# A change to a kernel

A Trainium2 kernel in raw Bass. Each change is traced through the code before it is run; then its result is given, and at the end why.

## The inputs

From the reference program:

~~~python
kernel_name = 'mk_gnn_preln_d1_gnn_r8_5a7bb6'
~~~

The reference program's inputs, by name, type and shape:

~~~text
x: float32 [12500, 16]
src: int32 [400000]
dst: int32 [400000]
edge_attr_8: float32 [400000, 8]
L0_gnn_edge_w: float32 [3, 8, 256]
L0_gnn_edge_b: float32 [3, 256]
L0_gnn_root_w: float32 [3, 16, 16]
L0_gnn_root_b: float32 [3, 16]
L0_gnn_bn_gamma: float32 [2, 16]
L0_gnn_bn_beta: float32 [2, 16]
L0_gnn_pred_w: float32 [16, 16]
L0_gnn_pred_b: float32 [16]
~~~

## The kernel

This version passes the check below. Parts that the changes do not touch are left out, as marked.

~~~python
from contextlib import ExitStack
import concourse.bass as bass
from concourse import mybir
P = 128
ALU = mybir.AluOpType
ACT = mybir.ActivationFunctionType
AX_X = mybir.AxisListType.X
F32 = mybir.dt.float32
F32R = mybir.dt.float32r
I16 = mybir.dt.int16
I32 = mybir.dt.int32
U8 = mybir.dt.uint8
TILES = 25
PICKED = 9
FETCHED = TILES - PICKED
FOLD = 4
FOLD_BITS = 2
BANKS = 4
SLOTS = 5
PAIR = 2
CUT = 14
ROUNDS = 4
QUAD = 4
PARTS = (slice(0, 5), slice(5, 9))
HALF = 5
KEYS = 3
TURNS = 3
WIN = 112
NODE_P = 125
ROOM = 4
SUB = 4
EPS = 1e-5
CREDIT = SLOTS
def gnn_kernel(nc, x, src, dst, edge_attr, edge_w, edge_b, root_w, root_b, gamma, beta, pred_w, pred_b, out):
    N, D = x.shape
    E, F = edge_attr.shape
    L = edge_w.shape[0]
    FD = F * D
    GE = P * TILES
    G = E // GE
    BODIES = G // SLOTS
    PER = N // NODE_P
    CHUNKS = PER // SUB
    CN = NODE_P * SUB
    WINDOWS = -(-N // WIN)
    assert E == G * GE and G == BODIES * SLOTS and FD == P and D * (F + 1) <= 512
    assert N == NODE_P * PER and PER == CHUNKS * SUB and CHUNKS % SLOTS == 0 and CN <= 512
    FINE = -(-N // (P * FOLD))
    SELW = FINE * D
    assert SELW <= 512
    table = nc.dram_tensor("node_table", [N, D], F32, kind="Internal").ap()
    keys = nc.dram_tensor("edge_keys", [G * PICKED, P], I16, kind="Internal").ap()
    def parts(a, tail=""):
        v = a.rearrange(f"(g e) {tail} -> g e {tail}", g=G)
        return [w.rearrange(f"g (p j) {tail} -> g p j {tail}", p=P)
                for w in (v[:, 0:P * FETCHED], v[:, P * FETCHED:GE])]
# ... lines 57 to 60 left out
    with ExitStack() as ctx:
        def sb(name, shape, dt=F32):
            return ctx.enter_context(nc.sbuf_tensor(name, shape, dt))
        def ps(name, shape):
            return ctx.enter_context(nc.psum_tensor(name, shape, F32))
        def sem(name):
            return ctx.enter_context(nc.semaphore(name))
        idx = [sb(f"idx{u}", [P, FETCHED], I32) for u in range(SLOTS)]
        ea = [sb(f"ea{u}", [P, TILES, F]) for u in range(SLOTS)]
        WIDTH = D + FD
        CUTS, WHOLES = CUT * WIDTH, (TILES - CUT) * WIDTH
        ROUND = CUTS // ROUNDS
        assert CUT <= FETCHED and CUTS % ROUNDS == 0 and ROUND <= 512
        xbig = sb("xbig", [P, CUTS + PAIR * WHOLES])
        xs = xbig[:, 0:CUTS].rearrange("p (a b) -> p a b", b=WIDTH)
        xw = [xbig[:, CUTS + i * WHOLES:CUTS + (i + 1) * WHOLES].rearrange("p (a b) -> p a b", b=WIDTH)
              for i in range(PAIR)]
        x_far = xbig[:, 0:CUTS + WHOLES].rearrange("p (a b) -> p a b", b=WIDTH)
        hot = [sb(f"hot{i}", [P, TILES, WIN], F32R) for i in range(PAIR)]
        cut_room = sb("cut_room", [P, CUTS])
        xcut = cut_room[:]
        assert ROOM * SUB * NODE_P <= CUTS
        xparts = sb("xparts", [P, 2, CUT, WIDTH], F32R)
        xg = [sb(f"xg{u}", [P, TILES, D]) for u in range(SLOTS)]
        key_all = sb("key_all", [P, KEYS, PICKED, P], I16)
# ... lines 86 to 88 left out
        distance = [sb(f"distance{i}", [P, HALF, P], mybir.dt.bfloat16) for i in range(FOLD)]
# ... lines 90 to 94 left out
        NODES = FOLD * SELW
        nodes_raw, nodes_cut = (xbig[:, i * NODES:(i + 1) * NODES].rearrange("p (k f d) -> p k f d", k=FOLD, d=D)
                                for i in range(2))
        dst_rel = sb("dst_rel", [P, G, TILES], I16)
        base_i = sb("base_i", [P, G], I32)
        far_i = sb("far_i", [P, 1], I32)
        GP = G * PICKED
        USED = max(PER * D, NODES)
# ... lines 103 to 146 left out
        far_a = sb("far_a", [P, 1])
        ln_m = sb("ln_m", [NODE_P, PER])
        ln_v = sb("ln_v", [NODE_P, PER])
        ln_r = sb("ln_r", [NODE_P, PER])
        bn_s = sb("bn_s", [D, CHUNKS, 6])
        bn_m = sb("bn_m", [D, 2])
        bn_d = sb("bn_d", [D, 1])
        bn_r = sb("bn_r", [D, 1])
        bn_a = sb("bn_a", [D, 1])
        bn_t = sb("bn_t", [D, 1])
        bn_b = sb("bn_b", [D, 1])
        bn_diag = sb("bn_diag", [D, 2 * D])
        far_idx = sb("far_idx", [P, TILES], I32)
        far_ea = sb("far_ea", [P, TILES, F])
        far_rel = sb("far_rel", [P, TILES])
        far_col = sb("far_col", [P, 1])
        far_col_i = sb("far_col_i", [P, 1], I32)
        bank = [ps(f"bank{i}", [P, 512]) for i in range(8)]
        QUADS = -(-G // QUAD)
        assert QUAD * WIN <= 512
        p_z = bank[0][0:WIN, 0:D + FD]
        p_agg = bank[2][0:D, 0:QUAD * WIN].rearrange("d (q w) -> d q w", w=WIN)
        p_parts = bank[0][0:WIN, 0:2 * (D + FD)]
        Z_T = 2 * (D + FD)
        assert Z_T + 2 * WIN <= 512
        p_zT, p_zxT = bank[0][:, Z_T:Z_T + WIN], bank[0][0:D, Z_T + WIN:Z_T + 2 * WIN]
        p_cut = bank[1][:, 0:ROUND]
        p_sel = [bank[3 + i][:, 0:SELW] for i in range(BANKS)]
        p_t = [bank[i][0:NODE_P, 0:SUB * D].rearrange("p (m d) -> p m d", d=D) for i in range(TURNS)]
        WIDE = TILES * F
        assert PAIR * WIDE + WIN <= 512
        p_ea = [bank[7][:, i * WIDE:(i + 1) * WIDE].rearrange("p (j f) -> p j f", f=F) for i in range(PAIR)]
# ... lines 179 to 182 left out
        s_dst = sem("dst_loaded")
# ... lines 184 to 206 left out
        s_gath = [sem(f"gathered{u}") for u in range(SLOTS)]
# ... lines 208 to 216 left out
        s_nodes = sem("nodes_split")
        s_dist = sem("distances_ready")
        s_low = sem("low_onehot_ready")
        s_pick = sem("tile_picked")
        s_taken = sem("pick_taken")
        s_mask = sem("masks_ready")
        s_xg = sem("picks_summed")
        s_xc = sem("rows_copied")
        s_ea = sem("features_in_psum")
        s_col = sem("columns_in_psum")
        s_hot = sem("onehot_ready")
        s_prod = sem("products_ready")
        s_seg = sem("segments_summed")
        s_cut = sem("products_cut")
        s_upper = sem("upper_parts_set")
        s_round = sem("upper_round_in_psum")
        s_first_prod = sem("split_products_ready")
        s_lower = sem("lower_parts_set")
        s_zl = sem("lower_sums_copied")
        s_z = sem("sums_joined")
        s_T = sem("sums_transposed")
        s_zT = sem("transposed_copied")
        s_mm = sem("messages_ready")
        s_add = sem("messages_added")
        s_x = sem("x_loaded")
# ... lines 242 to 246 left out
        s_fprod = sem("far_products_ready")
        s_fv = sem("far_vector_step")
        s_fhot = sem("far_onehot_ready")
# ... lines 250 to 254 left out
        s_fadd = sem("far_messages_added")
        block = ctx.enter_context(nc.Block())
        def chunk_of(c):
            return agg[:, 0:N].rearrange("d (p m) -> d m p", m=PER)[:, bass.ds(c * SUB, SUB), :]
        def bodies(eng):
            for b in range(BODIES):
                yield b, b == 0, b == BODIES - 1
        def node_chunks(eng, n0):
            for c in range(CHUNKS):
                yield c, c % SLOTS, n0 + c
        def quad_of(layer, g):
            return layer * QUADS + g // QUAD
        def ends_quad(g):
            return g % QUAD == QUAD - 1 or g == G - 1
        def apart(eng):
            eng.sem_inc(s_mark, 1)
        FAR = WINDOWS - 1
        def farthest(eng):
            eng.wait_ge(s_flag, 1)
            return eng.value_load(far_i[0:1, 0:1], min_val=0, max_val=N)
        @block.sync
        def _(sp):
            sp.dma_start(x_nm, x.rearrange("(p m) d -> p m d", m=PER)).then_inc(s_x, 16)
            sp.dma_start(w_all[:], edge_w.rearrange("l f (i o) -> (f i) l o", o=D)).then_inc(s_const, 16)
            sp.dma_start(eb_all[:], edge_b.rearrange("l (i o) -> i l o", o=D)).then_inc(s_const, 16)
# ... lines 280 to 283 left out
            sp.dma_start(pw[:], pred_w).then_inc(s_const, 16)
            sp.dma_start(pb[:], pred_b[None, :].to_broadcast([NODE_P, D])).then_inc(s_const, 16)
            def write_table(layer):
                sp.wait_ge(s_rows, layer + 1)
                sp.dma_start(table.rearrange("(p m) d -> p m d", m=PER), rows[:]).then_inc(s_table, 16)
                sp.wait_ge(s_table, layer * 16 + 16)
                sp.wait_ge(s_tail, layer + 1)
                whole = N // P
                by_block = table[0:whole * P, :].rearrange("(m p) d -> p m d", p=P)
                for k in range(FOLD):
                    count = len(range(k, whole, FOLD))
                    sp.dma_start(nodes_raw[:, k, 0:count, :], by_block[:, k::FOLD, :]).then_inc(s_nload, 16)
                sp.dma_start(nodes_raw[0:N - whole * P, whole % FOLD, whole // FOLD, :],
                             table[whole * P:N, :]).then_inc(s_nload, 16)
            def load_far(layer):
                with sp.Fori(0, G) as g:
                    n = layer * G + g
                    sp.wait_ge(s_fgo, n + 1)
                    for cols, of_src, of_ea in ((cols_f, src_f, ea_f), (cols_p, src_p, ea_p)):
                        sp.dma_start(far_idx[:, cols], of_src[bass.ds(g, 1), :, :]
                                     .rearrange("g p j -> (g p) j")).then_inc(s_fload, 16)
                        sp.dma_start(far_ea[:, cols, :], of_ea[bass.ds(g, 1), :, :, :]
                                     .rearrange("g p j f -> (g p) j f")).then_inc(s_fload, 16)
            def load_edges(layer, b, u):
                sp.wait_ge(s_prod, layer * G + b * SLOTS + (u + 1))
                g = bass.ds(b * SLOTS + u, 1)
                sp.dma_start(idx[u][:], src_f[g, :, :].rearrange("g p j -> (g p) j")).then_inc(s_idx[u], 16)
                sp.dma_start(ea[u][:, cols_f, :], ea_f[g, :, :, :]
                             .rearrange("g p j f -> (g p) j f")).then_inc(s_idx[u], 16)
                sp.dma_start(ea[u][:, cols_p, :], ea_p[g, :, :, :]
                             .rearrange("g p j f -> (g p) j f")).then_inc(s_idx[u], 16)
            def load_keys(layer, b, u):
                sp.wait_ge(s_keyd, 16)
                sp.wait_ge(s_low, (layer * G + b * SLOTS) * 2 + (2 * u + 2 * CREDIT - 2))
                sp.dma_start(
                    key[u % KEYS][:].rearrange("p t e -> p (t e)"),
                    keys[bass.ds((b * SLOTS + u) * PICKED, PICKED), :].rearrange("(a t) e -> a (t e)", a=1)
                    .to_broadcast([P, PICKED * P])).then_inc(s_key[u], 16)
            AHEAD = 2
            def load_others(layer):
                for u in range(AHEAD, SLOTS):
                    load_keys(layer, 0, u)
                for b in range(1, BODIES):
                    for u in range(SLOTS):
                        load_edges(layer, b, u)
                        load_keys(layer, b, u)
                far = farthest(sp)
                with sp.If(far > WIN - 1):
                    load_far(layer)
                sp.sem_inc(s_mark, 1)
# ... lines 334 to 352 left out
        def _(pool):
            pool.iota(col_i[:], [[1, P]], base=0, channel_multiplier=0).then_inc(s_iota, 1)
            pool.iota(row_i[:], [[0, 1]], base=0, channel_multiplier=1).then_inc(s_iota, 1)
            for k in range(FOLD):
                pool.iota(low_id_i[:, k:k + 1], [[0, 1]], base=k * P, channel_multiplier=1).then_inc(s_iota, 1)
            def gather_far(layer):
                with pool.Fori(0, G) as g:
                    pool.wait_ge(s_fload, (layer * G + g) * 64 + 64)
                    apart(pool)
                    for j in range(TILES):
                        pool.indirect_dma_start(
                            out=x_far[:, j, 0:D], out_offset=None, in_=table[:, :],
                            in_offset=bass.IndirectOffsetOnAxis(ap=far_idx[:, j:j + 1], axis=0),
                        ).then_inc(s_fgath, 16)
            def gather(layer):
                pool.wait_ge(s_table, layer * 16 + 16)
                apart(pool)
                for b in range(BODIES):
                    for u in range(SLOTS):
                        pool.wait_ge(s_idx[u], (layer * BODIES + b) * 48 + 48)
                        pool.wait_ge(s_seg, layer * G + b * SLOTS + (u + 1))
                        apart(pool)
                        for j in range(FETCHED):
                            pool.indirect_dma_start(
                                out=xg[u][:, j, :], out_offset=None, in_=table[:, :],
                                in_offset=bass.IndirectOffsetOnAxis(ap=idx[u][:, j:j + 1], axis=0),
                            ).then_inc(s_gath[u], 16)
                far = farthest(pool)
                with pool.If(far > WIN - 1):
                    gather_far(layer)
                pool.sem_inc(s_mark, 1)
            for layer in range(L):
                gather(layer)
        @block.vector
        def _(dve):
            steps = [0]
            def step(ins):
                steps[0] += 1
                ins.then_inc(s_v, 1)
                dve.wait_ge(s_v, steps[0])
# ... lines 393 to 397 left out
            def clear_tail():
                nc.vector.memset(nodes_raw[:, :, N // (P * FOLD):FINE, :], 0.0).then_inc(s_tail, 1)
# ... lines 400 to 410 left out
            nc.vector.tensor_copy(p_col, col[:, 0:WIN]).then_inc(s_col, 1)
            nc.vector.tensor_scalar(ident[:], col[:], row[:, 0:1], None, ALU.is_equal).then_inc(s_ident, 1)
            dve.wait_ge(s_x, 16)
            step(nc.vector.tensor_reduce(ln_m[:], x_nm, AX_X, ALU.add))
# ... lines 415 to 419 left out
            step(nc.vector.tensor_tensor(squares, rows[:], rows[:], ALU.mult))
            nc.vector.tensor_reduce(ln_v[:], squares, AX_X, ALU.add).then_inc(s_var, 1)
            dve.wait_ge(s_std, 1)
            step(nc.vector.reciprocal(ln_r[:], ln_v[:]))
            ln_rb = ln_r[:].unsqueeze(2).to_broadcast([NODE_P, PER, D])
            step(nc.vector.tensor_tensor(rows[:], rows[:], ln_rb, ALU.mult))
            clear_tail()
            nc.vector.tensor_scalar(rows[:], rows[:], 0.0, None, ALU.max).then_inc(s_rows, 1)
            dve.wait_ge(s_src, 16)
            step(nc.vector.tensor_scalar(src_int, src_pick, 7 + FOLD_BITS, None, ALU.logical_shift_right))
# ... lines 430 to 441 left out
            step(nc.vector.tensor_reduce(low_c[:], bank[0][0:G, 0:P], AX_X, ALU.min))
            nc.vector.tensor_scalar(low_d[:], ident[0:G, 0:G], low_c[:], None, ALU.mult).then_inc(s_base, 1)
            dve.wait_ge(s_baseT, 2)
            nc.vector.tensor_copy(base_i[:], bank[1][:, 0:G])
# ... lines 446 to 448 left out
            nc.vector.tensor_reduce(far_p[:], dst_rel[:].rearrange("p g j -> p (g j)"), AX_X,
                                    ALU.max).then_inc(s_base, 1)
            dve.wait_ge(s_baseT, 3)
            step(nc.vector.tensor_reduce(far_a[0:1, :], bank[0][0:1, 0:P], AX_X, ALU.max))
            nc.vector.tensor_copy(far_i[0:1, :], far_a[0:1, :]).then_inc(s_flag, 1)
            def set_weights(layer):
                nc.vector.tensor_copy(w_now[:], w_all[:, bass.ds(layer, 1), :].rearrange("p l o -> p (l o)"))
                nc.vector.tensor_copy(eb_now[:], eb_all[:, bass.ds(layer, 1), :].rearrange("p l o -> p (l o)"))
                nc.vector.tensor_copy(rw_now[:], rw_all[:, bass.ds(layer, 1), :].rearrange("p l o -> p (l o)")
                                      ).then_inc(s_w, 1)
            def root_sums(layer):
                for c, u, n in node_chunks(dve, layer * 2 * CHUNKS):
                    dve.wait_ge(s_root, n + (1 + CREDIT))
                    nc.vector.tensor_scalar(chunk_of(c), p_r[u % TURNS], rb_all[:, bass.ds(layer, 1)], None,
                                            ALU.add).then_inc(s_node, 1)
                dve.wait_ge(s_node, (layer * 2 + 1) * CHUNKS + CREDIT)
                apart(dve)
            def segments_far(layer):
                with dve.Fori(0, G) as g:
                    n = layer * G + g
                    done = n * (1 + 3 * FAR)
                    dve.sem_inc(s_fgo, 1)
                    nc.vector.tensor_copy(far_rel[:], dst_rel[:, bass.ds(g, 1), :].rearrange("p g j -> p (g j)"))
                    nc.vector.tensor_copy(far_col[:], low_a[:, bass.ds(g, 1)]).then_inc(s_fv, 1)
                    dve.wait_ge(s_fload, n * 64 + 64)
                    dve.wait_ge(s_fgath, n * (16 * TILES) + 16 * TILES)
                    products(x_far, x_far[:, :, 0:D], far_ea[:]).then_inc(s_fprod, 1)
                    with dve.Fori(0, FAR) as w:
                        m = n * FAR + w
                        dve.wait_ge(s_fv, done + w * 3 + 1)
                        nc.vector.tensor_scalar(far_rel[:], far_rel[:], -float(WIN), None, ALU.add).then_inc(s_fv, 1)
                        nc.vector.tensor_scalar(far_col[:], far_col[:], float(WIN), float(N), ALU.add,
                                                ALU.min).then_inc(s_fv, 1)
                        dve.wait_ge(s_fv, done + w * 3 + 3)
                        onehots(hot[0], far_rel[:]).then_inc(s_fhot, 1)
                        nc.vector.tensor_copy(far_col_i[:], far_col[:]).then_inc(s_fv, 1)
                        dve.wait_ge(s_fv, done + w * 3 + 4)
                        apart(dve)
                        base = dve.value_load(far_col_i[0:1, 0:1], min_val=0, max_val=N)
                        here = agg[:, bass.ds(base, WIN)]
                        dve.wait_ge(s_fmm, m + 1)
                        nc.vector.tensor_tensor(here, here, p_agg[:, 0, :], ALU.add).then_inc(s_fadd, 1)
                        dve.wait_ge(s_fadd, m + 1)
                        apart(dve)
            def onehots(buf, rel):
                return nc.vector.tensor_tensor(
                    buf[:], p_col.unsqueeze(1).to_broadcast([P, TILES, WIN]),
                    rel.unsqueeze(2).to_broadcast([P, TILES, WIN]), ALU.is_equal)
            def products(buf, rows_of, features):
                tiles = buf.shape[1]
                xj = rows_of.unsqueeze(2).to_broadcast([P, tiles, F, D])
                ef = features.unsqueeze(3).to_broadcast([P, tiles, F, D])
                return nc.vector.tensor_tensor(
                    buf[:, :, D:D + FD].rearrange("p j (f d) -> p j f d", d=D), xj, ef, ALU.mult)
            def split_nodes(layer):
                dve.wait_ge(s_keyd, 16)
                dve.wait_ge(s_nload, (layer + 1) * (16 * (FOLD + 1)))
                nc.vector.tensor_scalar(nodes_cut.bitcast(I32), nodes_raw.bitcast(I32), -(1 << 12), None,
                                        ALU.bitwise_and).then_inc(s_split, 1)
                dve.wait_ge(s_split, layer + 1)
                upper, lower = (nodes[i][:].rearrange("p k d f -> p k f d") for i in (1, 0))
                nc.vector.tensor_copy(upper, nodes_cut)
                nc.vector.tensor_tensor(lower, nodes_raw, nodes_cut, ALU.subtract).then_inc(s_nodes, 1)
                dve.wait_ge(s_nodes, layer + 1)
            def compare_targets(layer, b, u):
                k = layer * G + b * SLOTS + u
                dve.wait_ge(s_seg, k + CREDIT - 1)
                rel = dst_rel[:, bass.ds(b * SLOTS + u, 1), :].rearrange("p g j -> p (g j)")
                onehots(hot[k % PAIR], rel).then_inc(s_hot, 1)
            def set_masks(layer, b, u):
                k = layer * G + b * SLOTS + u
                g = b * SLOTS + u
                dve.wait_ge(s_taken, k * PICKED)
                nc.vector.tensor_tensor(
                    mask[k % PAIR][:], p_col[:, 0:FINE].unsqueeze(1).to_broadcast([P, PICKED, FINE]),
                    fine[:, g * PICKED:(g + 1) * PICKED].unsqueeze(2).to_broadcast([P, PICKED, FINE]),
                    ALU.is_equal).then_inc(s_mask, 1)
            def take_picks(layer, b, u, half, lower_of=None):
                k = layer * G + b * SLOTS + u
                t0, t1 = PARTS[half].start, PARTS[half].stop
                dve.wait_ge(s_mask, k + 1)
                dve.wait_ge(s_xg, k * 2 + half)
                for t in range(t0, t1):
                    dve.wait_ge(s_pick, k * PICKED + t + (1 + PICKED))
                    nc.vector.tensor_tensor(
                        spread[:, t - t0, :, :],
                        mask[k % PAIR][:, t, :].unsqueeze(1).to_broadcast([P, D, FINE]),
                        p_sel[t % BANKS].rearrange("p (d f) -> p d f", d=D), ALU.mult).then_inc(s_taken, 1)
                    if lower_of is not None and t < ROUNDS:
                        take_lower(lower_of, t)
                dve.wait_ge(s_taken, k * PICKED + (t1 + PICKED))
                nc.vector.tensor_reduce(xg[u % SLOTS][:, FETCHED + t0:FETCHED + t1, :],
                                        spread[:, 0:t1 - t0, :, :], AX_X, ALU.add).then_inc(s_xg, 1)
            def multiply_split(layer, b, u):
                k = layer * G + b * SLOTS + u
                body = layer * BODIES + b
                dve.wait_ge(s_ea, k + 1)
                dve.wait_ge(s_gath[u], body * (16 * FETCHED) + 16 * FETCHED)
                if k:
                    dve.wait_ge(s_lower, ROUNDS * k)
                products(xs, xg[u][:, 0:CUT, :], p_ea[k % PAIR][:, 0:CUT, :]).then_inc(s_first_prod, 1)
            def multiply_whole(layer, b, u):
                k = layer * G + b * SLOTS + u
                dve.wait_ge(s_xg, k * 2 + 2)
                dve.wait_ge(s_seg, k + CREDIT - 1)
                products(xw[k % PAIR], xg[u][:, CUT:TILES, :], p_ea[k % PAIR][:, CUT:TILES, :]).then_inc(s_prod, 1)
            def cut_upper(k):
                dve.wait_ge(s_xc, 2 * k + 1)
                dve.wait_ge(s_first_prod, k + 1)
                if k:
                    dve.wait_ge(s_upper, k)
                nc.vector.tensor_scalar(xcut.bitcast(I32), xbig[:, 0:CUTS].bitcast(I32), -(1 << 12), None,
                                        ALU.bitwise_and).then_inc(s_cut, 1)
            def take_lower(k, r):
                here = slice(r * ROUND, (r + 1) * ROUND)
                lower = xparts[:, 1, :, :].rearrange("p a b -> p (a b)")
                dve.wait_ge(s_round, ROUNDS * k + r + 1)
                dve.wait_ge(s_seg, k + CREDIT)
                nc.vector.tensor_tensor(lower[:, here], xbig[:, here], p_cut, ALU.subtract).then_inc(s_lower, 1)
            def join(k):
                dve.wait_ge(s_zl, k + 1)
                nc.vector.tensor_tensor(z[:], z_lower[:], p_z, ALU.add).then_inc(s_z, 1)
            def add(layer, b, u):
                k = layer * G + b * SLOTS + u
                base = dve.value_load(base_i[0:1, bass.ds(b * SLOTS + u, 1)], min_val=0, max_val=N - 1)
                here = agg[:, bass.ds(base, WIN)]
                dve.wait_ge(s_mm, quad_of(layer, b * SLOTS + u) + 1)
                dve.wait_ge(s_add, k + CREDIT)
                nc.vector.tensor_tensor(here, here, p_agg[:, (b * SLOTS + u) % QUAD, :], ALU.add).then_inc(s_add, 1)
            def add_quad(layer, g):
                for i in range(g - g % QUAD, g + 1):
                    add(layer, i // SLOTS, i % SLOTS)
            def copy_features(layer, b, u):
                body = layer * BODIES + b + u // SLOTS
                k = layer * G + b * SLOTS + u
                u = u % SLOTS
                dve.wait_ge(s_idx[u], body * 48 + 48)
                dve.wait_ge(s_prod, k + CREDIT - 1)
                nc.vector.tensor_copy(p_ea[k % PAIR], ea[u][:]).then_inc(s_ea, 1)
            def segments(layer):
                copy_features(layer, 0, 0)
# ... lines 590 to 615 left out
                add_quad(layer, G - 1)
                dve.wait_ge(s_add, layer * G + (G + CREDIT))
                apart(dve)
                far = farthest(dve)
# ... lines 620 to 628 left out
            BN_STEPS = 6
            for layer in range(L - 1):
                segments(layer)
                taken = [0]
                def link(ins):
                    taken[0] += 1
                    ins.then_inc(s_v, 1)
                    dve.wait_ge(s_v, layer * BN_STEPS + (steps[0] + taken[0]))
                dve.sem_inc(s_sum, 1)
                clear_tail()
                for c, u, n in node_chunks(dve, (layer * 2 + 1) * CHUNKS):
                    nc.vector.bn_stats(bn_s[:, bass.ds(c, 1), :].rearrange("d c s -> d (c s)"),
                                       agg[:, bass.ds(c * CN, CN)]).then_inc(s_stats, 1)
                    dve.wait_ge(s_root, n + (1 + CREDIT))
                    nc.vector.tensor_copy(rows[:, bass.ds(c * SUB, SUB), :], p_t[u % TURNS]).then_inc(s_node, 1)
# ... lines 644 to 671 left out
            for c, u, n in node_chunks(dve, (2 * L - 1) * CHUNKS):
                dve.wait_ge(s_root, n + (1 + CREDIT))
                nc.vector.tensor_tensor(rows[:, bass.ds(c * SUB, SUB), :], p_t[u % TURNS],
                                        x_nm[:, bass.ds(c * SUB, SUB), :], ALU.add).then_inc(s_node, 1)
            dve.wait_ge(s_node, 2 * L * CHUNKS + CREDIT)
            nc.vector.tensor_tensor(rows[:], rows[:], pb[:].unsqueeze(1).to_broadcast([NODE_P, PER, D]),
                                    ALU.add).then_inc(s_rows, 1)
        @block.scalar
        def _(act):
# ... lines 681 to 687 left out
            for cb in range(CHUNKS // SLOTS):
                for u in range(SLOTS):
                    c = cb * SLOTS + u
                    nc.scalar.activation(stage[u], rows[:, bass.ds(c * SUB, SUB), :], ACT.Copy).then_inc(s_stage, 1)
                for u in range(SLOTS):
                    c = cb * SLOTS + u
                    act.wait_ge(s_chT, cb * SLOTS + (u + 1))
                    nc.scalar.activation(chunk_of(c), p_r[u % TURNS], ACT.Copy).then_inc(s_first, 1)
            act.wait_ge(s_key16, PICKED)
            act.dma_start(keys.rearrange("(c q) p -> q c p", q=G), key16).then_inc(s_keyd, 16)
            act.wait_ge(s_first, CHUNKS)
            def normed(number, function=ACT.Relu, **norm):
                for c, u, n in node_chunks(act, number * CHUNKS):
                    act.wait_ge(s_root, n + 1)
                    nc.scalar.activation(hT[u][:], chunk_of(c), function, **norm).then_inc(s_hT, 1)
            normed(0)
            def copy_lower(k):
                act.wait_ge(s_seg, k + (1 + CREDIT))
                nc.scalar.activation(z_lower[:], p_parts[:, D + FD:], ACT.Copy).then_inc(s_zl, 1)
            def copy_upper(k):
                act.wait_ge(s_cut, k + 1)
                nc.scalar.activation(xparts[:, 0, :, :].rearrange("p a b -> p (a b)"), xcut, ACT.Copy)
                for r in range(ROUNDS):
                    if k + r:
                        act.wait_ge(s_lower, ROUNDS * k + r)
                    last = nc.scalar.activation(p_cut, xcut[:, r * ROUND:(r + 1) * ROUND], ACT.Copy)
                    last.then_inc(s_round, 1)
                act.wait_ge(s_round, ROUNDS * k + ROUNDS)
                act.sem_inc(s_upper, 1)
            def copy_transposed(s_trans, count, s_copied, place=0):
                act.wait_ge(s_trans, count)
                nc.scalar.activation(zT[:, place, :], p_zT, ACT.Copy)
                nc.scalar.activation(zxT[:, place, :], p_zxT, ACT.Copy).then_inc(s_copied, 1)
            def copy_sums(layer, g):
                if g % QUAD == 0 and layer + g:
                    act.wait_ge(s_mm, quad_of(layer, g))
                copy_transposed(s_T, layer * G + g + 1, s_zT, g % QUAD)
            def copy_segments_far(layer):
                with act.Fori(0, G) as g:
                    with act.Fori(0, FAR) as w:
                        m = (layer * G + g) * FAR + w
                        act.wait_ge(s_fseg, m + 1)
                        nc.scalar.activation(z[:], p_z, ACT.Copy).then_inc(s_fz, 1)
                        copy_transposed(s_fT, m + 1, s_fzT)
            def compare_keys(layer, b, u, half):
                body = layer * BODIES + b + u // SLOTS
                k = layer * G + b * SLOTS + u
                u = u % SLOTS
                tiles = PARTS[half]
                act.wait_ge(s_key[u], body * 16 + 16)
                act.wait_ge(s_pick, k * PICKED + tiles.stop)
                before = k * (4 * FOLD) + half * 2 * FOLD
                act.wait_ge(s_dist, before + 1)
                for f in range(FOLD):
                    nc.scalar.activation(distance[f][:, 0:tiles.stop - tiles.start, :], key[u % KEYS][:, tiles, :], ACT.Abs,
                                         bias=low_id[:, f:f + 1]).then_inc(s_dist, 1)
                for f in range(FOLD):
                    act.wait_ge(s_dist, before + f + 2)
                    nc.scalar.activation(low_hot[:, f, tiles, :], distance[f][:, 0:tiles.stop - tiles.start, :], ACT.Relu,
                                                bias=one[:], scale=-1.0).then_inc(s_dist, 1)
                act.wait_ge(s_dist, before + 2 * FOLD + 1)
                act.sem_inc(s_low, 1)
            def copy_rows(layer, b, u):
                k = layer * G + b * SLOTS + u
                act.wait_ge(s_gath[u], (layer * BODIES + b) * (16 * FETCHED) + 16 * FETCHED)
                if k:
                    act.wait_ge(s_lower, ROUNDS * k)
                nc.scalar.activation(xs[:, :, 0:D], xg[u][:, 0:CUT, :], ACT.Copy).then_inc(s_xc, 1)
            def copy_other_rows(layer, b, u):
                k = layer * G + b * SLOTS + u
                act.wait_ge(s_xg, k * 2 + 2)
                act.wait_ge(s_seg, k + CREDIT - 1)
                nc.scalar.activation(xw[k % PAIR][:, :, 0:D], xg[u][:, CUT:TILES, :], ACT.Copy).then_inc(s_xc, 1)
            def copy_segments(layer):
                for u, half in ((0, 0), (0, 1), (1, 0), (1, 1)):
                    compare_keys(layer, 0, u, half)
                for b, first, last in bodies(act):
                    for u in range(SLOTS):
                        k = layer * G + b * SLOTS + u
                        copy_rows(layer, b, u)
                        if not (first and u == 0):
                            copy_lower(k - 1)
                        copy_other_rows(layer, b, u)
                        copy_upper(k)
                        if not (first and u == 0):
                            copy_sums(layer, b * SLOTS + u - 1)
                        if not (last and u >= SLOTS - 2):
                            compare_keys(layer, b, u + 2, 0)
                            compare_keys(layer, b, u + 2, 1)
                copy_lower(layer * G + (G - 1))
                copy_sums(layer, G - 1)
                far = farthest(act)
                with act.If(far > WIN - 1):
                    copy_segments_far(layer)
                act.sem_inc(s_mark, 1)
# ... lines 783 to 794 left out
        def _(pe):
# ... lines 796 to 812 left out
            for c in range(PICKED):
                if c >= 2:
                    pe.wait_ge(s_key16, c - 1)
                nc.tensor.transpose(bank[c % 2][0:G, 0:P], flat[:, c * G:(c + 1) * G], ident[:]).then_inc(s_keyT, 1)
            pe.wait_ge(s_key16, PICKED)
            pe.wait_ge(s_base, 1)
            nc.tensor.transpose(bank[0][0:G, 0:P], low_p[:], ident[:]).then_inc(s_baseT, 1)
            pe.wait_ge(s_base, 2)
            nc.tensor.matmul(bank[1][:, 0:G], ones[0:G, :], low_d[:], start=True, stop=True).then_inc(s_baseT, 1)
            pe.wait_ge(s_base, 3)
            nc.tensor.transpose(bank[0][0:1, 0:P], far_p[:], ident[:]).then_inc(s_baseT, 1)
            pe.wait_ge(s_first, CHUNKS)
            def root_products(layer):
                pe.wait_ge(s_w, layer + 1)
                apart(pe)
                for c, u, n in node_chunks(pe, layer * 2 * CHUNKS):
                    pe.wait_ge(s_hT, n + 1)
                    pe.wait_ge(s_node, n + (CREDIT - 1))
                    apart(pe)
                    nc.tensor.matmul(p_r[u % TURNS], rw_now[:], hT[u][:], start=True, stop=True).then_inc(s_root, 1)
            root_products(0)
            def sum_tiles(wholes, onehots):
                for j in (*range(CUT - 1), *range(CUT, TILES), CUT - 1):
                    ends = dict(start=j == 0, stop=j == CUT - 1)
                    if j < CUT:
                        last = nc.tensor.matmul(p_parts, onehots[:, j, :],
                                                xparts[:, :, j, :], **ends)
                    else:
                        nc.tensor.matmul(p_z, onehots[:, j, :].bitcast(F32), wholes[:, j - CUT, :], **ends)
                return last
            def sum_tiles_far(products, onehots):
                for j in range(TILES):
                    last = nc.tensor.matmul(p_z, onehots[:, j, :].bitcast(F32), products[:, j, :],
                                            start=j == 0, stop=j == TILES - 1)
                return last
            def transpose_sums():
                nc.tensor.transpose(p_zT, z[:, D:D + FD], ident[0:WIN, 0:WIN])
                return nc.tensor.transpose(p_zxT, z[:, 0:D], ident[0:WIN, 0:WIN])
            def messages(count=1):
                to = p_agg[:, 0:count, :].rearrange("d q w -> d (q w)")
                nc.tensor.matmul(to, w_now[:], zT[:, 0:count, :].rearrange("p q w -> p (q w)"), start=True, stop=False)
                return nc.tensor.matmul(to, eb_now[:], zxT[:, 0:count, :].rearrange("d q w -> d (q w)"),
                                        start=False, stop=True)
            def segment_sums_far(layer):
                with pe.Fori(0, G) as g:
                    pe.wait_ge(s_fprod, layer * G + g + 1)
                    apart(pe)
                    with pe.Fori(0, FAR) as w:
                        m = (layer * G + g) * FAR + w
                        pe.wait_ge(s_fhot, m + 1)
                        sum_tiles_far(x_far, hot[0]).then_inc(s_fseg, 1)
                        pe.wait_ge(s_fz, m + 1)
                        transpose_sums().then_inc(s_fT, 1)
                        pe.wait_ge(s_fzT, m + 1)
                        messages().then_inc(s_fmm, 1)
            def pick(layer, b, u, t):
                k = layer * G + b * SLOTS + u
                for half, tiles in enumerate(PARTS):
                    if t == tiles.start:
                        pe.wait_ge(s_low, k * 2 + (half + 1 + 2 * CREDIT))
                before = t - BANKS if t >= BANKS else max(range(t, PICKED, BANKS)) - PICKED
                pe.wait_ge(s_taken, k * PICKED + (before + 1 + PICKED))
                for f in range(FOLD):
                    for i in (1, 0):
# ... lines 877 to 881 left out
            def transposes_of(k):
                pe.wait_ge(s_z, k + 1)
                transpose_sums().then_inc(s_T, 1)
            def messages_of(layer, g):
                count = g % QUAD + 1
                pe.wait_ge(s_zT, layer * G + g + 1)
                pe.wait_ge(s_add, layer * G + g - count + 1 + CREDIT)
                messages(count).then_inc(s_mm, 1)
            def segment_sums(layer):
                pe.wait_ge(s_nodes, layer + 1)
                apart(pe)
                pe.wait_ge(s_node, (layer * 2 + 1) * CHUNKS + CREDIT)
                apart(pe)
                for t in range(PICKED):
                    pick(layer, 0, 0, t)
                for b, first, last in bodies(pe):
                    for u in range(SLOTS):
                        k = layer * G + b * SLOTS + u
                        for t in range(PICKED):
                            if not (last and u == SLOTS - 1):
                                pick(layer, b, u + 1, t)
                            if t == 4 and not (first and u == 0):
                                transposes_of(k - 1)
                            if t == 7 and not (first and u == 0) and ends_quad(b * SLOTS + u - 1):
                                messages_of(layer, b * SLOTS + u - 1)
                        pe.wait_ge(s_hot, k + 1)
                        pe.wait_ge(s_xc, 2 * k + 2)
                        pe.wait_ge(s_prod, k + (1 + CREDIT))
                        pe.wait_ge(s_upper, k + 1)
                        pe.wait_ge(s_lower, ROUNDS * k + ROUNDS)
                        if k:
                            pe.wait_ge(s_zT, k)
                        sum_tiles(xw[k % PAIR], hot[k % PAIR]).then_inc(s_seg, 1)
                transposes_of(layer * G + (G - 1))
                messages_of(layer, G - 1)
                far = farthest(pe)
                with pe.If(far > WIN - 1):
                    segment_sums_far(layer)
                pe.sem_inc(s_mark, 1)
            for layer in range(L - 1):
                segment_sums(layer)
                for c, u, n in node_chunks(pe, (layer * 2 + 1) * CHUNKS):
                    pe.wait_ge(s_hT, n + 1)
                    pe.wait_ge(s_node, n + (CREDIT - 1))
                    apart(pe)
                    for m in range(SUB):
# ... lines 928 to 930 left out
                apart(pe)
                nc.tensor.matmul(p_norm, ones[0:D, 0:NODE_P], bn_diag[:], start=True, stop=True).then_inc(s_norm, 1)
                root_products(layer + 1)
            segment_sums(L - 1)
            for c, u, n in node_chunks(pe, (2 * L - 1) * CHUNKS):
                pe.wait_ge(s_hT, n + 1)
                pe.wait_ge(s_node, n + (CREDIT - 1))
                apart(pe)
                for m in range(SUB):
                    last = nc.tensor.matmul(p_t[u % TURNS][:, m, :], hT[u][:, m, :], pw[:], start=True, stop=True)
                last.then_inc(s_root, 1)
def kernel(**inputs):
# ... lines 943 to 955 left out
    for name, a in laid.items():
        a = _np.ascontiguousarray(a)
        arrays[f"in_{name}"] = a
        args.append(nc.dram_tensor(f"in_{name}", a.shape, _mybir.dt.from_np(a.dtype), kind="ExternalInput").ap())
    o = nc.dram_tensor("out_x", w["x"].shape, _mybir.dt.float32, kind="ExternalOutput").ap()
# ... lines 961 to 964 left out
~~~

## The check

Each version is built for the chip and then run in the instruction-level simulator with its race detector on. The run must end, and the outputs must be finite and agree with the reference within bounds. A version can fail by a data race, a semaphore race, a deadlock, NaN or inf, wrong values, a read of memory that it has not written, or a refusal by the build. The simulator fills memory that was never written with NaN and refuses most reads of bytes that still belong to an earlier tile.

## Change 1, to the kernel above

~~~diff
--- before.py
+++ after.py
@@ -11,7 +11,7 @@
 I32 = mybir.dt.int32
 U8 = mybir.dt.uint8
 TILES = 25
-PICKED = 9
+PICKED = 10
 FETCHED = TILES - PICKED
 FOLD = 4
 FOLD_BITS = 2
@@ -21,10 +21,12 @@
 CUT = 14
 ROUNDS = 4
 QUAD = 4
-PARTS = (slice(0, 5), slice(5, 9))
+PARTS = (slice(0, 5), slice(5, 10))
 HALF = 5
 KEYS = 3
 TURNS = 3
+RESTS = (5, 12)
+EARLY = 6
 WIN = 112
 NODE_P = 125
 ROOM = 4
@@ -70,7 +72,12 @@
         WIDTH = D + FD
         CUTS, WHOLES = CUT * WIDTH, (TILES - CUT) * WIDTH
         ROUND = CUTS // ROUNDS
-        assert CUT <= FETCHED and CUTS % ROUNDS == 0 and ROUND <= 512
+        SPLIT = slice(EARLY, EARLY + CUT)
+        LATE = slice(EARLY + CUT, TILES)
+        EACH = EARLY // len(RESTS)
+        assert EARLY == EACH * len(RESTS) and all(EACH * (i + 1) <= r for i, r in enumerate(RESTS))
+        assert FETCHED <= SPLIT.stop <= FETCHED + PARTS[0].stop
+        assert CUTS % ROUNDS == 0 and ROUND <= 512
         xbig = sb("xbig", [P, CUTS + PAIR * WHOLES])
         xs = xbig[:, 0:CUTS].rearrange("p (a b) -> p a b", b=WIDTH)
         xw = [xbig[:, CUTS + i * WHOLES:CUTS + (i + 1) * WHOLES].rearrange("p (a b) -> p a b", b=WIDTH)
@@ -156,9 +163,10 @@
         bn_t = sb("bn_t", [D, 1])
         bn_b = sb("bn_b", [D, 1])
         bn_diag = sb("bn_diag", [D, 2 * D])
-        far_idx = sb("far_idx", [P, TILES], I32)
-        far_ea = sb("far_ea", [P, TILES, F])
-        far_rel = sb("far_rel", [P, TILES])
+        far_idx, far_ea, far_rel = (
+            distance[i][:].rearrange("p a b -> p (a b)").bitcast(dt)[:, 0:n]
+            for i, dt, n in ((0, I32, TILES), (1, F32, TILES * F), (2, F32, TILES)))
+        far_ea = far_ea.rearrange("p (j f) -> p j f", f=F)
         far_col = sb("far_col", [P, 1])
         far_col_i = sb("far_col_i", [P, 1], I32)
         bank = [ps(f"bank{i}", [P, 512]) for i in range(8)]
@@ -226,6 +234,7 @@
         s_col = sem("columns_in_psum")
         s_hot = sem("onehot_ready")
         s_prod = sem("products_ready")
+        s_early = sem("early_products_ready")
         s_seg = sem("segments_summed")
         s_cut = sem("products_cut")
         s_upper = sem("upper_parts_set")
@@ -364,6 +373,14 @@
                             out=x_far[:, j, 0:D], out_offset=None, in_=table[:, :],
                             in_offset=bass.IndirectOffsetOnAxis(ap=far_idx[:, j:j + 1], axis=0),
                         ).then_inc(s_fgath, 16)
+            def multiply_early(layer, b, u, i):
+                k = layer * G + b * SLOTS + u
+                here = slice(i * EACH, (i + 1) * EACH)
+                pool.wait_ge(s_seg, k + CREDIT - 1)
+                nc.gpsimd.tensor_tensor(
+                    xw[k % PAIR][:, here, D:D + FD].rearrange("p j (f d) -> p j f d", d=D),
+                    xg[u][:, here, :].unsqueeze(2).to_broadcast([P, EACH, F, D]),
+                    ea[u][:, here, :].unsqueeze(3).to_broadcast([P, EACH, F, D]), ALU.mult).then_inc(s_early, 1)
             def gather(layer):
                 pool.wait_ge(s_table, layer * 16 + 16)
                 apart(pool)
@@ -373,6 +390,9 @@
                         pool.wait_ge(s_seg, layer * G + b * SLOTS + (u + 1))
                         apart(pool)
                         for j in range(FETCHED):
+                            if j in RESTS:
+                                pool.wait_ge(s_gath[u], (layer * BODIES + b) * (16 * FETCHED) + 16 * j)
+                                multiply_early(layer, b, u, RESTS.index(j))
                             pool.indirect_dma_start(
                                 out=xg[u][:, j, :], out_offset=None, in_=table[:, :],
                                 in_offset=bass.IndirectOffsetOnAxis(ap=idx[u][:, j:j + 1], axis=0),
@@ -468,19 +488,19 @@
                     n = layer * G + g
                     done = n * (1 + 3 * FAR)
                     dve.sem_inc(s_fgo, 1)
-                    nc.vector.tensor_copy(far_rel[:], dst_rel[:, bass.ds(g, 1), :].rearrange("p g j -> p (g j)"))
+                    nc.vector.tensor_copy(far_rel, dst_rel[:, bass.ds(g, 1), :].rearrange("p g j -> p (g j)"))
                     nc.vector.tensor_copy(far_col[:], low_a[:, bass.ds(g, 1)]).then_inc(s_fv, 1)
                     dve.wait_ge(s_fload, n * 64 + 64)
                     dve.wait_ge(s_fgath, n * (16 * TILES) + 16 * TILES)
-                    products(x_far, x_far[:, :, 0:D], far_ea[:]).then_inc(s_fprod, 1)
+                    products(x_far, x_far[:, :, 0:D], far_ea).then_inc(s_fprod, 1)
                     with dve.Fori(0, FAR) as w:
                         m = n * FAR + w
                         dve.wait_ge(s_fv, done + w * 3 + 1)
-                        nc.vector.tensor_scalar(far_rel[:], far_rel[:], -float(WIN), None, ALU.add).then_inc(s_fv, 1)
+                        nc.vector.tensor_scalar(far_rel, far_rel, -float(WIN), None, ALU.add).then_inc(s_fv, 1)
                         nc.vector.tensor_scalar(far_col[:], far_col[:], float(WIN), float(N), ALU.add,
                                                 ALU.min).then_inc(s_fv, 1)
                         dve.wait_ge(s_fv, done + w * 3 + 3)
-                        onehots(hot[0], far_rel[:]).then_inc(s_fhot, 1)
+                        onehots(hot[0], far_rel).then_inc(s_fhot, 1)
                         nc.vector.tensor_copy(far_col_i[:], far_col[:]).then_inc(s_fv, 1)
                         dve.wait_ge(s_fv, done + w * 3 + 4)
                         apart(dve)
@@ -544,14 +564,15 @@
                 body = layer * BODIES + b
                 dve.wait_ge(s_ea, k + 1)
                 dve.wait_ge(s_gath[u], body * (16 * FETCHED) + 16 * FETCHED)
+                dve.wait_ge(s_xg, k * 2 + 1)
                 if k:
                     dve.wait_ge(s_lower, ROUNDS * k)
-                products(xs, xg[u][:, 0:CUT, :], p_ea[k % PAIR][:, 0:CUT, :]).then_inc(s_first_prod, 1)
+                products(xs, xg[u][:, SPLIT, :], p_ea[k % PAIR][:, SPLIT, :]).then_inc(s_first_prod, 1)
             def multiply_whole(layer, b, u):
                 k = layer * G + b * SLOTS + u
                 dve.wait_ge(s_xg, k * 2 + 2)
                 dve.wait_ge(s_seg, k + CREDIT - 1)
-                products(xw[k % PAIR], xg[u][:, CUT:TILES, :], p_ea[k % PAIR][:, CUT:TILES, :]).then_inc(s_prod, 1)
+                products(xw[k % PAIR][:, EARLY:, :], xg[u][:, LATE, :], p_ea[k % PAIR][:, LATE, :]).then_inc(s_prod, 1)
             def cut_upper(k):
                 dve.wait_ge(s_xc, 2 * k + 1)
                 dve.wait_ge(s_first_prod, k + 1)
@@ -750,14 +771,16 @@
             def copy_rows(layer, b, u):
                 k = layer * G + b * SLOTS + u
                 act.wait_ge(s_gath[u], (layer * BODIES + b) * (16 * FETCHED) + 16 * FETCHED)
+                act.wait_ge(s_xg, k * 2 + 1)
                 if k:
                     act.wait_ge(s_lower, ROUNDS * k)
-                nc.scalar.activation(xs[:, :, 0:D], xg[u][:, 0:CUT, :], ACT.Copy).then_inc(s_xc, 1)
+                nc.scalar.activation(xs[:, :, 0:D], xg[u][:, SPLIT, :], ACT.Copy).then_inc(s_xc, 1)
             def copy_other_rows(layer, b, u):
                 k = layer * G + b * SLOTS + u
                 act.wait_ge(s_xg, k * 2 + 2)
                 act.wait_ge(s_seg, k + CREDIT - 1)
-                nc.scalar.activation(xw[k % PAIR][:, :, 0:D], xg[u][:, CUT:TILES, :], ACT.Copy).then_inc(s_xc, 1)
+                nc.scalar.activation(xw[k % PAIR][:, 0:EARLY, 0:D], xg[u][:, 0:EARLY, :], ACT.Copy)
+                nc.scalar.activation(xw[k % PAIR][:, EARLY:, 0:D], xg[u][:, LATE, :], ACT.Copy).then_inc(s_xc, 1)
             def copy_segments(layer):
                 for u, half in ((0, 0), (0, 1), (1, 0), (1, 1)):
                     compare_keys(layer, 0, u, half)
@@ -832,13 +855,15 @@
                     nc.tensor.matmul(p_r[u % TURNS], rw_now[:], hT[u][:], start=True, stop=True).then_inc(s_root, 1)
             root_products(0)
             def sum_tiles(wholes, onehots):
-                for j in (*range(CUT - 1), *range(CUT, TILES), CUT - 1):
-                    ends = dict(start=j == 0, stop=j == CUT - 1)
-                    if j < CUT:
+                split = range(SPLIT.start, SPLIT.stop)
+                whole = (*range(EARLY), *range(LATE.start, TILES))
+                for j in (*split[:-1], *whole, split[-1]):
+                    ends = dict(start=j == split[0], stop=j == split[-1])
+                    if j in split:
                         last = nc.tensor.matmul(p_parts, onehots[:, j, :],
-                                                xparts[:, :, j, :], **ends)
+                                                xparts[:, :, j - EARLY, :], **ends)
                     else:
-                        nc.tensor.matmul(p_z, onehots[:, j, :].bitcast(F32), wholes[:, j - CUT, :], **ends)
+                        nc.tensor.matmul(p_z, onehots[:, j, :].bitcast(F32), wholes[:, whole.index(j), :], **ends)
                 return last
             def sum_tiles_far(products, onehots):
                 for j in range(TILES):
@@ -907,6 +932,7 @@
                         pe.wait_ge(s_hot, k + 1)
                         pe.wait_ge(s_xc, 2 * k + 2)
                         pe.wait_ge(s_prod, k + (1 + CREDIT))
+                        pe.wait_ge(s_early, len(RESTS) * (k + 1))
                         pe.wait_ge(s_upper, k + 1)
                         pe.wait_ge(s_lower, ROUNDS * k + ROUNDS)
                         if k:
~~~

### Trace

1. The diff, in order.
- `PICKED` 9→10, so `FETCHED` 16→15; `key_all`, `keys`, `GP` and the counts on `s_pick`, `s_taken`, `s_gath` change. `PARTS[1]` becomes tiles 5..9. `RESTS = (5, 12)`, `EARLY = 6`.
- `SPLIT` is 6..19, `LATE` is 20..24, `EACH` is 3, with new asserts.
- `far_idx`, `far_ea`, `far_rel` become bitcast views of `distance[0..2]`.
- New semaphore `s_early`.
- New `multiply_early` on GpSimd reads `xg[u]` and `ea[u]` and writes `xw[k % PAIR]`; it is called inside `gather` at j = 5 and 12.
- The far code uses the views.
- `multiply_split`/`copy_rows` use `SPLIT` and wait `s_xg >= 2k+1`; `multiply_whole`/`copy_other_rows` use `LATE`, and ACT also copies the early rows.
- `sum_tiles` is reordered; PE waits `s_early`.

2. Shapes. `FD == P` and `ROUND <= 512` need 14*(D+128)/4 <= 512, so D <= 18; `PAIR * WIDE + WIN <= 512` needs F <= 8. Hence D = 16, F = 8, WIDTH = 144, CUTS = 2016, WHOLES = 11*144 = 1584. The asserts hold: 6 = 3*2; 3 <= 5, 6 <= 12; 15 <= 20 <= 20. ROUND = 504.

3. Is each product tile written? Tiles 0..2 and 3..5 come from Pool and go to `xw` places 0..5; 20..24 go to places 5+1..10 from DVE; 6..19 go to `xs` 0..13. ACT fills columns 0:D of each. `sum_tiles` uses `j - EARLY` = 0..13 and `whole.index(j)` = 0..5, 6..10. Tile 6 starts the group over all of `p_parts`, `p_z` tiles accumulate in its first half, and tile 19 stops it. This is consistent.

4. Are the rows in `xg` ready? Tiles 6..14 are fetched, 15..19 come from half 0 of the picks, 20..24 from half 1. `s_xg >= 2k+1` covers 15..19 and `s_xg >= 2k+2` covers the rest. At j = 5 five gathers have been issued, and `s_gath >= base + 80` can only be met when all five have landed; at j = 12 the bound is 192 with twelve issued. No later DMA can fill the count. `ea[u]` is covered by `s_idx[u] >= 48(body)+48`. GpSimd touches only SBUF here, which is legal.

5. Does the tenth pick stall? For t = 9 `before` = 5, so PE waits until tile 5 of that group, in half 1, is taken; formerly t = 8 needed only tile 4, in half 0. `sum_tiles(k)` follows pick(k+1, 9). If DVE placed `join(k)` ahead of half 1 of group k+1, this would be a cycle: `join(k)` needs `s_zl`, which needs `s_seg` for k. That order lies in `segments`, partly left out, so it stays open. The call shape `lower_of` with `u % SLOTS` fits half 0 of k+1 being taken in iteration k, so the new `s_xg >= 2k+1` wait is plausibly already met.

6. Far views. `distance[i]` holds 5*128 bf16 = 1280 bytes; `far_ea` needs 25*8*4 = 800. The loads wait for `s_fgo`, which DVE raises after all `s_add`; that depends on PE sums, which depend on `s_low`, raised after the ACT reads. ACT returns to `distance` only after its own far loop, whose last sums need the last far one-hots. Closed.

7. Is the early write to `xw` ordered behind earlier sums? `s_seg` carries a credit of 5, as PE's `k + (1 + CREDIT)` reader shows, so `s_seg >= k + 4` means group k-2 is summed. That frees `xw[k % PAIR]` from group k-2. For k = 0 the bound is 4 and the credit alone meets it.

8. Who else owns those bytes at k = 0? `nodes_raw, nodes_cut` are `xbig[:, i * NODES:(i + 1) * NODES]` with NODES = 4*FINE*16 = 64*FINE. `xw[0]` begins at column 2016. `nodes_cut` ends at 128*FINE, so it reaches `xw[0]` when FINE >= 16, that is N > 7680. N is a multiple of 2500 by the asserts. A group of 3200 edges in a window of 112 nodes points to about 32 edges per node. At N = 10000, FINE = 20, NODES = 1280 and `nodes_cut` is columns 1280..2559. The first early product writes from 2032 to 2447, inside it; the second writes tiles 3..5 from 2464.

9. Is Pool held until `split_nodes` is done? Its path for a layer's first group is `wait_ge(s_table, ...)`, `s_idx[0]`, `s_seg >= k+1`, five gathers, `s_gath`, then `s_seg >= k+4`. None of these follows from `s_nload`, `s_split` or `s_nodes`. On the other side DVE waits `s_keyd` and `s_nload`, writes `nodes_cut`, then reads it twice. Its loads start after the same `s_table` count as the gathers, so the two sides run side by side. In the earlier form every `xw` writer came after: DVE in its own queue with `s_nodes` waited, and ACT's rows behind `s_xg`, which needs picks, which need `s_nodes`. The Pool writer has no such edge. In layer 1 the bound at k = G only asks for the previous layer's group G-2, so the gap repeats.

10. Is `ea[u]` free when reloaded? `load_edges` for group k waits `s_prod >= k+1`, meaning `multiply_whole` of k-5 is done. That DVE instruction does not wait for `s_early`. The only link is that Pool issued the product before gathers 12..14, whose completion DVE awaited. The Trainium skill's GPSIMD page says Q7 cores are not synchronised by consecutive Pool instructions and that descriptors come from one pair of cores, so those gathers do not prove that other cores finished reading `ea[u]`. A second unordered pair, write by DMA against read by Pool, whatever N is. `xg[u]` is safe: its reload waits `s_seg` for k-5, and PE waited `s_early` there.

11. Other counts. `mask` reuse waits `s_taken >= k*PICKED`, with credit PICKED, so group k-2 is taken. `low_hot` halves wait `s_pick` up to `tiles.stop`. The initial credits and the preamble's use of `GP` lie in left-out lines.

12. Weighing. The strongest fault is the Pool write to `xw[0]` against `nodes_cut` in `split_nodes`, present in each layer when N is above 7680; next is the `ea[u]` reload against the early product. The possible cycle at the tenth pick depends on unseen order and ranks lower. Wrong values could follow from the overlap, but the race would be reported first. The forecast is a data race.

Verdict before the run: it fails with a data race (chance of passing: 25 in 100).

### Result

The version failed with a data race.

~~~text
RaceCondition: Single-core race (core 0)
WRITE(xbig) without proper synchronization with prior op WRITE(xbig) that updates dst_loaded to 16, but this WRITE only waited on dst_loaded >= 0. The prior op is SDMA packets on HWDGE queue of Activation (qActDynamicHW) engines 0,1,2,3,4,5,6,7,8,9,10,11,12,13,14,15 (#1 on engine 0).
Prior Instruction I-53162 : ACT DMACopy out=[dt.int32@xbig_set+1600:[[5184, 128], [25, 125], [1, 15]]] in=[dt.int32@in_dst_set:[[15, 128], [3200, 125], [1, 15]]] queue=qActDynamicHW mode=Copy oob_is_err=True cce_op=AluOpType.bypass single_packet=False ant_dge_precooked=True  update:S[dst_loaded]+=16
Current Instruction I-2883 :  PL TensorTensor wait:S[segments_summed]>=4 out=[dt.float32@xbig_set+2032:[[5184, 128], [144, 3], [1, 128]]] in=[dt.float32@xg0_set:[[400, 128], [16, 3], [0, 8], [1, 16]], dt.float32@ea0_set:[[200, 128], [1, 24], [0, 16]]] op=AluOpType.mult  update:S[early_products_ready]++1
~~~

## Trying a fix

Steps 8 and 9 found the missing edge. The message shows its preamble case: `early_products_ready`'s Pool write at `xbig` column 2032 waits only `segments_summed` >= 4, while the `dst_loaded` DMA fills rows from 1600. `s_nodes` must hold the first product. Step 10's `ea[u]` reload gets `s_early` behind `s_prod`.

~~~diff
--- before.py
+++ after.py
@@ -377,4 +377,6 @@
                 k = layer * G + b * SLOTS + u
                 here = slice(i * EACH, (i + 1) * EACH)
+                if not (b or u):
+                    pool.wait_ge(s_nodes, layer + 1)
                 pool.wait_ge(s_seg, k + CREDIT - 1)
                 nc.gpsimd.tensor_tensor(
@@ -573,4 +575,5 @@
                 dve.wait_ge(s_xg, k * 2 + 2)
                 dve.wait_ge(s_seg, k + CREDIT - 1)
+                dve.wait_ge(s_early, len(RESTS) * (k + 1))
                 products(xw[k % PAIR][:, EARLY:, :], xg[u][:, LATE, :], p_ea[k % PAIR][:, LATE, :]).then_inc(s_prod, 1)
             def cut_upper(k):
~~~

`s_nodes` follows the vector queue's preamble and its last use of `nodes_cut`, and needs no gather of that layer, so the Pool write is ordered without a cycle. The `s_early` wait asks only for two products whose own bounds DVE already meets, and it makes `s_prod` cover the Pool reads of `ea[u]`. The main risk is the tenth pick of step 5, which the race may have hidden: it can deadlock if `join(k)` precedes half 1 of group k+1. Chance of passing: 69 in 100.

The patched version passed the check.

The run confirms the patched version as a whole in the simulator; it was not run on a chip. The patch cures the fault and gives up the overlap of each layer's first product with the node split. The wait stands in the Pool queue, so the layer's gathers from the sixth on are held behind it too. That `s_nodes` follows the dst load rests on left-out lines. The `s_early` hunk was not tested alone. It puts the wait on `multiply_whole`, which does not need it. A wait in `load_edges` for the products of the slot's previous group would order the reload as well, and would hold the SP queue instead.

## Why change 1 failed

The rule is in the code and the message: two accesses of the same bytes from different queues, at least one of them a write, must be ordered by waits, direct or through other engines. `s_table` follows `s_rows`, which the vector engine raises in the normalisation, before the printed `dve.wait_ge(s_src, 16)`, so it says nothing of the loads used later in the set-up. Before the change, the waits that the vector engine had already passed in its queue and the `s_xg` wait on ScalarE protected these lines. A chip could lose dst words or the products; not run.

The trace in hindsight. The forecast of a data race was right. Steps 7 to 9 decided it: the Pool writer of `xw[0]` has no edge to the earlier users of `xbig`, and the credit meets its `s_seg` bound. The prior user they named was `nodes_cut`; the reported one is the dst load, whose view is left out. The `nodes_cut` pair stands in the failing code by the same gap once N exceeds 7680, and the patched version closes it too. N = 10000 in step 8 was a guess. Step 7 names the wrong reader for the credit: PE's `k + (1 + CREDIT)` wait is on `s_prod`, and the one on `s_seg` is ScalarE's in `copy_lower`. The credit of 5 stands. Step 9's example for layer 1 is loose: the message shows 125 groups, so group G writes `xw[1]`, and the next group is the one that writes `xw[0]`. The gap repeats there, and Pool's queue order puts that group behind the patch's wait.

Step 10's second pair is real by the waits, though no run reported it; the patched version orders it with `s_early` in `multiply_whole`. Step 5 rested on `segments`, partly left out; the patched version keeps ten picks and passes, so that doubt ends for the simulator.

To carry over. When a write moves to another engine's queue, check its first trip against every earlier use of the shared buffer, set-up loads included, because the waits that the old engine had already passed no longer cover it and a credit may make its wait pass at once.
